# A change to a kernel

A Trainium2 kernel in Tile. Each change is traced through the code before it is run; then its result is given, and at the end why.

## The kernel

This version passes the check below. Parts that the changes do not touch are left out, as marked.

~~~python
from contextlib import ExitStack
import concourse.bass as bass
import concourse.tile as tile
from concourse import mybir
from concourse.bass import ds
from concourse.masks import make_identity
from concourse._compat import with_exitstack
F32 = mybir.dt.float32
BF16 = mybir.dt.bfloat16
I32 = mybir.dt.int32
U16 = mybir.dt.uint16
AF = mybir.ActivationFunctionType
ALU = mybir.AluOpType
AX = mybir.AxisListType
PSUM = bass.MemoryType.PSUM
DRAM = bass.MemoryType.DRAM
DVE = mybir.EngineType.DVE
PE = mybir.EngineType.PE
SP = mybir.EngineType.SP
P = 128
# ... lines 21 to 39 left out
):
    nc = tc.nc
    N, C = x.shape
    E = src.shape[0]
    HC = W.shape[1]
    D = a.shape[0] // 2
    H = HC // D
    HID = W1.shape[1]
    NX = Wg.shape[1]
    KC = C // P
    KH = HID // P
# ... lines 51 to 58 stand in the diff
    T = ND + NC
    HT = T // 3
    TW = HC + 2 * H
    FB = 4
    NPH = -(-NB // FB)
    G = P // 4
# ... lines 65 to 71 stand in the diff
    const = ctx.enter_context(tc.tile_pool(name="const", bufs=1))
    dram = ctx.enter_context(tc.tile_pool(name="scratch", bufs=1, space=DRAM))
    dram4 = ctx.enter_context(tc.tile_pool(name="scratch4", bufs=4, space=DRAM))
    table = dram.tile([N, TW], F32, name="table")
    keys = dram.tile([NWIN, WIN], I32, name="keys")
    by_expert = dram.tile([SPARE + P, RW], F32, name="by_expert")
    ident = const.tile([P, P], F32, name="ident")
    make_identity(nc, ident)
    iota_s = const.tile([P, NS], F32, name="iota_s")
    nc.gpsimd.iota(iota_s, pattern=[[1, NS]], base=0, channel_multiplier=0,
                   allow_small_or_imprecise_dtypes=True)
    iota_r = iota_s[:, :P]
    iota_p = const.tile([P, 1], F32, name="iota_p")
    nc.gpsimd.iota(iota_p, pattern=[[0, 1]], base=0, channel_multiplier=1,
                   allow_small_or_imprecise_dtypes=True)
    slot_of = const.tile([P, NC], F32, name="slot_of")
    nc.gpsimd.iota(slot_of, pattern=[[P, NC]], base=0, channel_multiplier=1,
                   allow_small_or_imprecise_dtypes=True)
    before = const.tile([P, P], F32, name="before")
    nc.vector.tensor_scalar(before, iota_r, iota_p, None, op0=ALU.is_gt)
    ones = const.tile([P, P], F32, name="ones")
    nc.vector.memset(ones, 1.0)
# ... lines 94 to 102 stand in the diff
    src_term = const.tile([P, NB, 2 * H, 3], BF16, name="src_term")
    def rows_of(b):
        return min(P, N - b * P)
    def rsqrt(pool, o, var, name):
        n = list(var.shape)
        ve = pool.tile(n, F32, name=name + "ve")
        nc.vector.tensor_scalar(ve, var, EPS, None, op0=ALU.add)
        gi = pool.tile(n, I32, name=name + "gi")
        nc.vector.tensor_single_scalar(gi, ve.bitcast(I32), 1, op=ALU.logical_shift_right)
        nc.vector.tensor_scalar(gi, gi, -1.0, float(0x5F375A00), op0=ALU.mult, op1=ALU.add)
        g = gi.bitcast(F32)
        sq = pool.tile(n, F32, name=name + "sq")
        for it in range(3):
# ... lines 116 to 303 stand in the diff
        fc = edges.enter_context(tc.tile_pool(name="ffnc", bufs=1))
        fw = edges.enter_context(tc.tile_pool(name="ffnw", bufs=2))
        pfix = edges.enter_context(tc.tile_pool(name="pfix", bufs=1, space=PSUM))
        ps2 = edges.enter_context(tc.tile_pool(name="eps2", bufs=2, space=PSUM))
        pff = edges.enter_context(tc.tile_pool(name="pff", bufs=3, space=PSUM))
# ... lines 309 to 314 stand in the diff
            seen["latest"] = "win"
            nc.gpsimd.indirect_dma_start(
                out=win[b], out_offset=None, in_=keys[:, :],
                in_offset=bass.IndirectOffsetOnAxis(ap=first[:, b:b + 1], axis=1))
        def split(b):
            w = win.pop(b)
# ... lines 321 to 335 left out
        def gather_late(b):
            k = kept[b]
            k["pm"] = ps2.tile([P, 512], F32, name="pm")
# ... lines 339 to 385 left out
            wg = gp.tile([P, HT, TW], F32, name="wg")
# ... lines 387 to 448 left out
        nc.gpsimd.iota(order, pattern=[[-1, NX]], base=NX, channel_multiplier=0,
                       allow_small_or_imprecise_dtypes=True)
        heads = fc.tile([P, NX], F32, name="heads")
        nc.gpsimd.iota(heads, pattern=[[CAP, NX]], base=0, channel_multiplier=0,
                       allow_small_or_imprecise_dtypes=True)
# ... lines 454 to 468 left out
        def normed(v, name):
            xn = fw.tile([P, C], F32, name=name)
            nc.scalar.activation(xn, v[:, :C], AF.Identity, bias=v[:, C:C + 1], scale=v[:, C + 1:C + 2])
            return xn
        def turn(xns):
            pT = pff.tile([P, 512], F32, name="pf")
# ... lines 475 to 479 left out
        def turned(pT, n):
            xT = fw.tile([P, KC, 2 * P], F32, name="xT")
            nc.scalar.copy(xT[:, :, :n * P], pT[:, :KC * n * P].rearrange("p (k t) -> p k t", k=KC))
            return xT
        def hidden(xT, hT, n, js):
            w = n * P
# ... lines 486 to 494 stand in the diff
            bs = blocks_of(k)
            nb = len(bs)
            rr, mom = res[k]["rows"], res[k].pop("mom")
            rsqrt(fw, rr[:, :nb, C + 1], mom[:, :nb, 1], "n2")
            nc.vector.scalar_tensor_tensor(rr[:, :nb, C], mom[:, :nb, 0], -1.0, rr[:, :nb, C + 1],
                                           op0=ALU.mult, op1=ALU.mult)
# ... lines 501 to 509 left out
        def g_hidden(k, i, part):
            if part == 0:
                res[k]["hT", i] = fw.tile([P, KH, 2 * P], F32, name="hT")
            xT = res[k]["xT", i] if part == 0 else res[k].pop(("xT", i))
            hidden(xT, res[k]["hT", i], len(pair_of(k, i)), range(part * KH // 2, (part + 1) * KH // 2))
        def g_logits(k, i):
            w = len(pair_of(k, i)) * P
            hT = res[k].pop(("hT", i))
# ... lines 518 to 524 stand in the diff
            w = len(pair_of(k, i)) * P
            lgT = fw.tile([P, 2 * P], F32, name="lgT")
            nc.scalar.copy(lgT[:, :w], res[k].pop(("plg", i))[:, :w])
            res[k]["lgT", i] = lgT
        def g_fold(k, i):
# ... lines 530 to 536 stand in the diff
            if i == 0:
# ... lines 538 to 544 stand in the diff
            mx = res[k]["mx"] = fw.tile([P, FB], F32, name="mx")
            nc.vector.tensor_reduce(mx[:, :nb], lg, AX.X, ALU.max)
            nc.vector.tensor_sub(lg, lg, mx[:, :nb].unsqueeze(2).to_broadcast([P, nb, NX]))
        def g_exp(k):
            lg = res[k]["lg"][:, :len(blocks_of(k))]
            nc.scalar.activation(lg, lg, AF.Exp)
        def g_choose(k):
            bs = blocks_of(k)
# ... lines 553 to 583 left out
            at = fw.tile([P, FB + 1, NX], F32, name="at")
# ... lines 585 to 590 left out
            place = fw.tile([P, FB], F32, name="place")
            nc.vector.tensor_reduce(place[:, :nb], at[:, :nb], AX.X, ALU.add)
            place_i = res[k]["place"] = fw.tile([P, FB], I32, name="place_i")
# ... lines 594 to 603 left out
        def pad_lists():
            end_i = fw.tile([1, NX], I32, name="end_i")
            nc.vector.tensor_copy(end_i, count[:1])
            for e in range(NX):
                _, eo = nc.values_load_multi_w_load_instructions(
                    end_i[:, e:e + 1], engines=[SP], min_val=0, max_val=SPARE - P,
                    skip_runtime_bounds_check_because="a list holds N rows at most")
                st = nc.sync.dma_start(out=by_expert[ds(eo[0], P), :], in_=blank)
                distinct(st.ins, "rows")
        def tabulate(k, n, last):
# ... lines 614 to 631 left out
            tab_f = fw.tile([1, 2, NMAX], F32, name="tab_f")[:, :, :n]
# ... lines 633 to 635 left out
            nc.vector.tensor_mul(pickd, pickd, shift.unsqueeze(1).to_broadcast([1, n, NX]))
            nc.vector.tensor_reduce(tab_f[:, 1, :], pickd, AX.X, ALU.add)
            nc.vector.tensor_add(tab_f[:, 1, :], tab_f[:, 1, :], iota_s[:1, :n])
            if last:
                spare = fw.tile([1, NMAX], F32, name="spare")[:, :n]
                nc.vector.tensor_scalar(spare, tab_f[:, 1, :], -1.0, float(SPARE // P), op0=ALU.mult, op1=ALU.add)
# ... lines 642 to 653 stand in the diff
                nc.sync.dma_start(out=sr[:, i, :], in_=by_expert[ds(ro[i], P), :])
        def w_xn(k, t0, nt):
            sr = res[k]["sr", t0]
            res[k]["wxn", t0] = [normed(sr[:, i, :], "xnr") for i in range(nt)]
        def w_turn(k, t0, nt):
            res[k]["wpT", t0] = turn(res[k].pop(("wxn", t0)))
        def w_turned(k, t0, nt):
            res[k]["wxT", t0] = turned(res[k].pop(("wpT", t0)), nt)
        def w_hidden(k, t0, nt, part):
            if part == 0:
                res[k]["whT", t0] = fw.tile([P, KH, 2 * P], F32, name="hT")
            xT = res[k]["wxT", t0] if part == 0 else res[k].pop(("wxT", t0))
# ... lines 666 to 678 stand in the diff
                idx = res[k]["idx", t0] = fw.tile([P, 2], I32, name="idx", bufs=4)
                nc.vector.tensor_copy(idx, sr[:, :, C + 3])
            y = res[k]["y", t0, i] = fw.tile([P, C], F32, name="y", bufs=3)
            nc.vector.scalar_tensor_tensor(y, res[k].pop(("py", t0, i))[:, :C], sr[:, i, C + 2:C + 3], sr[:, i, :C],
                                           op0=ALU.mult, op1=ALU.add)
        def w_send(k, t0, i):
            apart("out")
            st = nc.gpsimd.indirect_dma_start(
# ... lines 687 to 695 stand in the diff
            at(u - 6, 24, split, b)
            at(u - 5, 40, gather_late, b)
            at(u - 4, 16, choose, b)
            at(u - 3, 40, spread, b)
            at(u - 1, 26, compare, b)
            at(u, 42, factors, b)
# ... lines 702 to 710 left out
        for k in range(NPH):
            bs = blocks_of(k)
# ... lines 713 to 760 left out
        for _, _, _, fn, args in sorted(plan):
# ... lines 762 to 779 left out
):
    keep = ctx.enter_context(tc.tile_pool(name="keep", bufs=1))
    odd = keep.tile([1, 1], I32, name="odd")
# ... lines 783 to 804 left out
):
    nc = tc.nc
    N, C = x.shape
    E = src.shape[0]
    HC = W.shape[1]
    D = a.shape[0] // 2
    H = HC // D
    HID = W1.shape[1]
    NX = Wg.shape[1]
    KC = C // P
    KH = HID // P
    EPS = 1e-5
    SLOPE = 0.2
    NB = -(-N // P)
    NBP = NB + 1
    EC = -(-E // P)
    G = 4
    NT = -(-((EC * P + NBP * (P - 1)) // P) // G) * G
    DA = D + 1
    TW = H * DA + H
    AW = H * DA
    SW = 2 * H
    NBLK = 4
    cuts = [EC * i // NBLK for i in range(NBLK + 1)]
    const = ctx.enter_context(tc.tile_pool(name="g_const", bufs=1))
    dram = ctx.enter_context(tc.tile_pool(name="g_scratch", bufs=1, space=DRAM))
    table = dram.tile([N, TW], F32, name="table")
    slots = dram.tile([P * NT, 2], I32, name="slots")
    ident = const.tile([P, P], F32, name="ident")
    make_identity(nc, ident)
    iota_r = const.tile([P, P], F32, name="iota_r")
    nc.gpsimd.iota(iota_r, pattern=[[1, P]], base=0, channel_multiplier=0,
                   allow_small_or_imprecise_dtypes=True)
    iota_p = const.tile([P, 1], F32, name="iota_p")
    nc.gpsimd.iota(iota_p, pattern=[[0, 1]], base=0, channel_multiplier=1,
                   allow_small_or_imprecise_dtypes=True)
# ... lines 841 to 854 left out
    def rows_of(b):
        return min(P, N - b * P)
    def norm_of(pool, stats_in, rows, name):
        st = pool.tile([P, len(stats_in), 6], F32, name=name + "st")
        for i, v in enumerate(stats_in):
            nc.vector.bn_stats(st[:rows, i, :], v)
        mv = pool.tile([P, 2], F32, name=name + "mv")
        nc.vector.bn_aggr(mv[:rows], st[:rows].rearrange("p a s -> p (a s)"))
        rs = pool.tile([P, 1], F32, name=name + "rs")
# ... lines 864 to 866 left out
    with ExitStack() as sort:
        sp = sort.enter_context(tc.tile_pool(name="g_sort", bufs=1))
        sw = sort.enter_context(tc.tile_pool(name="g_sortw", bufs=2))
        sps = sort.enter_context(tc.tile_pool(name="g_sortps", bufs=1, space=PSUM))
        def load_edges(name, v, fill):
            t = sp.tile([P, EC], I32, name=name)
            nc.vector.memset(t, fill)
            full = E // EC
            nc.sync.dma_start(out=t[:full, :], in_=v[:full * EC].rearrange("(p c) -> p c", c=EC))
            if E > full * EC:
                nc.sync.dma_start(out=t[full:full + 1, :E - full * EC],
                                  in_=v[full * EC:].rearrange("(p c) -> p c", p=1))
            return t
        src_i = load_edges("src_i", src, NB * P)
        dst_i = load_edges("dst_i", dst, 0)
# ... lines 882 to 886 left out
        nc.vector.tensor_single_scalar(blk_i, src_i, 7, op=ALU.arith_shift_right)
# ... lines 888 to 892 left out
        before = sp.tile([P, P], F32, name="before")
        nc.vector.tensor_scalar(before, iota_r, iota_p, None, op0=ALU.is_gt)
        upto = sp.tile([P, P], F32, name="upto")
        nc.vector.tensor_scalar(upto, iota_r, iota_p, None, op0=ALU.is_ge)
        ones = sp.tile([P, P], F32, name="ones")
        nc.vector.memset(ones, 1.0)
        cnt = sp.tile([P, NBLK, NBP], F32, name="cnt")
# ... lines 900 to 916 left out
        p_all = sps.tile([P, NBP], F32, name="p_all")
        nc.tensor.matmul(p_all, ones, row, start=True, stop=True)
        p_pre = sps.tile([P, NBP], F32, name="p_pre")
        nc.tensor.matmul(p_pre, before, row, start=True, stop=True)
# ... lines 921 to 923 left out
        base = sp.tile([P, NBLK, NBP], F32, name="base")
# ... lines 925 to 937 left out
        nc.gpsimd.iota(iota_t, pattern=[[1, NT]], base=0, channel_multiplier=0,
                       allow_small_or_imprecise_dtypes=True)
        past = sp.tile([NBP, NT], F32, name="past")
        nc.vector.tensor_scalar(past, iota_t, end, None, op0=ALU.is_ge)
        for t0 in range(0, NT, 512):
# ... lines 943 to 946 left out
        slot = sp.tile([P, EC], F32, name="slot")
# ... lines 948 to 973 left out
        cp = sort.enter_context(tc.tile_pool(name="g_projc", bufs=1))
        wp = sort.enter_context(tc.tile_pool(name="g_projw", bufs=3))
        pps = sort.enter_context(tc.tile_pool(name="g_projps", bufs=2, space=PSUM))
        w_sb = cp.tile([P, KC, HC], F32, name="w_sb")
# ... lines 978 to 980 left out
        a_bc = cp.tile([P, 2 * D], F32, name="a_bc")
# ... lines 982 to 987 left out
            xn = wp.tile([P, C], F32, name="xn")
            nc.vector.tensor_scalar(xn[:r], xt[:r], mv[:r, 0:1], rs[:r], op0=ALU.subtract, op1=ALU.mult)
            pT = pps.tile([P, KC, P], F32, name="pT")
            for k in range(KC):
                nc.tensor.transpose(pT[:, k, :r], xn[:r, k * P:(k + 1) * P], ident[:r, :r])
            xT = wp.tile([P, KC, P], F32, name="xT")
            nc.scalar.copy(xT[:, :, :r], pT[:, :, :r])
            pW = pps.tile([P, HC], F32, name="pW")
            for k in range(KC):
                nc.tensor.matmul(pW[:r], xT[:, k, :r], w_sb[:, k, :], start=(k == 0), stop=(k == KC - 1))
            tb = wp.tile([P, TW], F32, name="tb")
# ... lines 999 to 1002 left out
            junk = wp.tile([P, D], F32, name="junk")
# ... lines 1004 to 1014 left out
    wts = ctx.enter_context(tc.tile_pool(name="g_wts", bufs=1))
    w1_sb = wts.tile([P, KC, HID], F32, name="w1_sb")
    nc.sync.dma_start(out=w1_sb, in_=W1.rearrange("(k p) f -> p k f", p=P))
    b1_sb = wts.tile([P, KH], F32, name="b1_sb")
    with nc.allow_non_contiguous_dma(reason="one small load"):
        nc.sync.dma_start(out=b1_sb, in_=b1.rearrange("(j p) -> p j", p=P))
    wg_sb = wts.tile([P, KH, NX], F32, name="wg_sb")
    nc.sync.dma_start(out=wg_sb, in_=Wg.rearrange("(j p) e -> p j e", p=P))
    bg_bc = wts.tile([P, NX], F32, name="bg_bc")
# ... lines 1024 to 1026 left out
    wd_sb = wts.tile([P, KH, NX, C], F32, name="wd_sb")
    for e in range(NX):
        nc.sync.dma_start(out=wd_sb[:, :, e, :], in_=Wd[e].rearrange("(j p) c -> p j c", p=P))
    with ExitStack() as edges:
        gp = edges.enter_context(tc.tile_pool(name="g_gath", bufs=3))
        ep = edges.enter_context(tc.tile_pool(name="g_edge", bufs=2))
# ... lines 1033 to 1037 left out
            wg = gp.tile([P, G, TW], F32, name="wg")
# ... lines 1039 to 1065 left out
            lo = ep.tile([P, G, H], F32, name="lo")
# ... lines 1067 to 1107 left out
        for t0 in range(G, NT + G, G):
# ... lines 1109 to 1137 left out
        fw = ffn.enter_context(tc.tile_pool(name="g_ffnw", bufs=2))
# ... lines 1139 to 1142 left out
        nc.gpsimd.iota(order, pattern=[[-1, NX]], base=NX, channel_multiplier=0,
                       allow_small_or_imprecise_dtypes=True)
        for b0 in range(0, NB, 4):
# ... lines 1146 to 1162 left out
            hT = fw.tile([P, KH, 4 * P], F32, name="hT")
            for j in range(KH):
                ph = q2.tile([P, 4 * P], F32, name="ph")
# ... lines 1166 to 1170 left out
            pl = q1.tile([P, 4, NX], F32, name="pl")
# ... lines 1172 to 1210 left out
                    py = q2.tile([P, 2, C], F32, name="py")
# ... lines 1212 to 1228 left out
    arrays, args = {}, []
# ... lines 1230 to 1233 left out
    for i, (shape, dtype) in enumerate(_OUTS):
# ... lines 1235 to 1241 left out
~~~

## The check

Each version is built for the chip and then run in the instruction-level simulator with its race detector on. The run must end, and the outputs must be finite and agree with the reference within bounds. A version can fail by a data race, a semaphore race, a deadlock, NaN or inf, wrong values, a read of memory that it has not written, or a refusal by the build. The simulator fills memory that was never written with NaN and refuses most reads of bytes that still belong to an earlier tile. Tile gives a tile its slot at its first write; tiles of one tag take their slots in the order in which the code first writes them, while other ready work may be reordered; a deadlock over slots is found when the kernel is built.

## Change 1, to the kernel above

~~~diff
--- before.py
+++ after.py
@@ -51,8 +51,9 @@
     EPS = 1e-5
     SLOPE = 0.2
     NB = -(-N // P)
+    E0 = E // P
     EC = -(-E // P)
-    ES = 1024
+    ES = -(-EC // 16) * 16
     ND, NC, WIN = 14, 4, 40
     NR = WIN - ND
     NS = NC * P
@@ -65,7 +66,6 @@
     RW = C + 4
     CAP = (-(-N // P) + 1) * P
     SPARE = NX * CAP
-    KW = KH + 1
     NMAX = 2 * NX
     SPREAD = 60.0
     NWIN = -(-P * ES // WIN) + 1
@@ -94,9 +94,12 @@
     token = const.tile([P, NB], F32, name="token")
     nc.gpsimd.iota(token, pattern=[[P, NB]], base=0, channel_multiplier=1,
                    allow_small_or_imprecise_dtypes=True)
+    ones_bf = const.tile([P, P], BF16, name="ones_bf")
+    nc.gpsimd.memset(ones_bf, 1.0)
+    bd3 = const.tile([3, NX * C], BF16, name="bd3")
     blank = const.tile([P, RW], F32, name="blank")
-    nc.vector.memset(blank, 0.0)
-    nc.vector.memset(blank[:, RW - 1:], float(N))
+    nc.gpsimd.memset(blank, 0.0)
+    nc.gpsimd.memset(blank[:, RW - 1:], float(N))
     first = const.tile([P, NB], I32, name="first")
     base = const.tile([P, NB], F32, name="base")
     stop = const.tile([P, NB], F32, name="stop")
@@ -116,188 +119,21 @@
             nc.vector.tensor_mul(sq, g, g)
             nc.vector.scalar_tensor_tensor(sq, sq, -0.5, ve, op0=ALU.mult, op1=ALU.mult)
             nc.vector.scalar_tensor_tensor(o if it == 2 else g, sq, 1.5, g, op0=ALU.add, op1=ALU.mult)
-    with ExitStack() as pre:
-        sp = pre.enter_context(tc.tile_pool(name="sort", bufs=1))
-        wp = pre.enter_context(tc.tile_pool(name="projw", bufs=3))
-        gpool = pre.enter_context(tc.tile_pool(name="projg", bufs=2))
-        sps = pre.enter_context(tc.tile_pool(name="sortps", bufs=1, space=PSUM))
-        pps = pre.enter_context(tc.tile_pool(name="projps", bufs=2, space=PSUM))
-        def load_edges(name, v, fill):
-            t = sp.tile([P, EC], I32, name=name)
-            nc.vector.memset(t, fill)
-            full = E // EC
-            nc.sync.dma_start(out=t[:full, :], in_=v[:full * EC].rearrange("(p c) -> p c", c=EC))
-            if E > full * EC:
-                nc.sync.dma_start(out=t[full:full + 1, :E - full * EC],
-                                  in_=v[full * EC:].rearrange("(p c) -> p c", p=1))
-            return t
-        src_i = load_edges("src_i", src, NB * P)
-        dst_i = load_edges("dst_i", dst, 0)
-        w_sb = sp.tile([P, KC, TW], F32, name="w_sb")
-        nc.scalar.dma_start(out=w_sb[:, :, :HC], in_=W.rearrange("(k p) c -> p k c", p=P))
-        bias = sp.tile([P, TW], F32, name="bias")
-        nc.scalar.dma_start(out=bias[:, :HC], in_=Wb.partition_broadcast(P))
-        a_bc = sp.tile([P, 2 * D], F32, name="a_bc")
-        nc.scalar.dma_start(out=a_bc, in_=a.partition_broadcast(P))
-        keya = sp.tile([P, ES], I32, name="keya")
-        keyb = sp.tile([P, ES], I32, name="keyb")
-        nc.vector.memset(keya[:, EC:], 0x43FFE000)
-        nc.vector.tensor_scalar(keya[:, :EC], src_i, 13, 0x40000000,
-                                op0=ALU.logical_shift_left, op1=ALU.bitwise_or)
-        nc.vector.tensor_tensor(keya[:, :EC], keya[:, :EC], dst_i, op=ALU.bitwise_or)
-        mark = sp.tile([P, NB], I32, name="mark")
-        nc.gpsimd.iota(mark, pattern=[[1, NB]], base=0, channel_multiplier=0)
-        nc.vector.tensor_scalar(mark, mark, 20, 0x400FFFFF,
-                                op0=ALU.logical_shift_left, op1=ALU.bitwise_or)
-        nmark = sp.tile([P, NB], F32, name="nmark")
-        nc.vector.tensor_scalar(nmark, mark.bitcast(F32), -1.0, None, op0=ALU.mult)
-        bal = sp.tile([P, NB], F32, name="bal")
-        raw = sp.tile([P, EC], F32, name="raw")
-        nc.vector.tensor_copy(raw.bitcast(I32), keya[:, :EC])
-        for b in range(NB):
-            junk = wp.tile([P, EC], F32, name="sgn", bufs=1)
-            nc.scalar.activation(junk, raw, AF.Sign, bias=nmark[:, b:b + 1], accum_out=bal[:, b:b + 1])
-        cur, nxt = keya.bitcast(F32), keyb.bitcast(F32)
-        half = 1
-        while half < ES:
-            d, flip = half, True
-            while d:
-                v = cur.rearrange("p (n s d) -> p n s d", s=2, d=d)
-                o = nxt.rearrange("p (n s d) -> p n s d", s=2, d=d)
-                lo, hi = v[:, :, 0, :], v[:, :, 1, ::-1] if flip else v[:, :, 1, :]
-                olo, ohi = o[:, :, 0, :], o[:, :, 1, ::-1] if flip else o[:, :, 1, :]
-                nc.vector.tensor_tensor(olo, lo, hi, op=ALU.min)
-                nc.vector.tensor_tensor(ohi, lo, hi, op=ALU.max)
-                cur, nxt = nxt, cur
-                d, flip = d // 2, False
-            half *= 2
-        flat = keys.rearrange("n w -> (n w)")
-        nc.sync.dma_start(out=flat[:P * ES].rearrange("(p c) -> p c", c=ES), in_=cur.bitcast(I32))
-        tail = sp.tile([1, NWIN * WIN - P * ES], I32, name="tail")
-        nc.vector.memset(tail, 0x43FFE000)
-        nc.sync.dma_start(out=flat[P * ES:].rearrange("(p c) -> p c", p=1), in_=tail)
-        pos = sp.tile([P, NB + 1], F32, name="pos")
-        nc.vector.memset(pos[:, :1], 0.0)
-        nc.vector.tensor_scalar(pos[:, 1:], bal, -0.5, 0.5 * EC, op0=ALU.mult, op1=ALU.add)
-        row0 = sp.tile([P, 1], F32, name="row0")
-        nc.vector.tensor_scalar(row0, iota_p, float(ES), None, op0=ALU.mult)
-        nc.vector.tensor_scalar(first, pos[:, :NB], row0, None, op0=ALU.add)
-        cnt = sp.tile([P, NB], F32, name="cnt")
-        nc.vector.tensor_sub(cnt, pos[:, 1:], pos[:, :NB])
-        over = sp.tile([P, NB], F32, name="over")
-        nc.vector.tensor_scalar(over, cnt, float(-ND), 0.0, op0=ALU.add, op1=ALU.max)
-        p_bas = sps.tile([P, NB], F32, name="p_bas")
-        nc.tensor.matmul(p_bas, before, over, start=True, stop=True)
-        nc.vector.tensor_copy(base, p_bas)
-        nc.vector.tensor_add(stop, base, over)
-        p_all = sps.tile([P, NB], F32, name="p_all")
-        nc.tensor.matmul(p_all, ones, over, start=True, stop=True)
-        bad = sp.tile([P, 3], F32, name="bad")
-        junk1 = sp.tile([P, NB], F32, name="junk1")
-        nc.vector.tensor_scalar(junk1, cnt, float(WIN), None, op0=ALU.is_gt, op1=ALU.max,
-                                accum_out=bad[:, 0:1])
-        nc.vector.tensor_scalar(junk1, p_all, float(NS), None, op0=ALU.is_gt, op1=ALU.max,
-                                accum_out=bad[:, 1:2])
-        junk2 = sp.tile([P, D], F32, name="junk2")
-        for h in range(H):
-            for j, av in ((HC + h, a_bc[:, D:]), (HC + H + h, a_bc[:, :D])):
-                for k in range(KC):
-                    nc.vector.scalar_tensor_tensor(junk2, w_sb[:, k, h * D:(h + 1) * D], 1.0, av,
-                                                   op0=ALU.mult, op1=ALU.mult,
-                                                   accum_out=w_sb[:, k, j:j + 1])
-                nc.vector.scalar_tensor_tensor(junk2, bias[:, h * D:(h + 1) * D], 1.0, av,
-                                               op0=ALU.mult, op1=ALU.mult, accum_out=bias[:, j:j + 1])
-        sq = sp.tile([P, KC, H], F32, name="sq")
-        nc.vector.tensor_mul(sq, w_sb[:, :, HC:HC + H], w_sb[:, :, HC:HC + H])
-        p_sq = sps.tile([P, H], F32, name="p_sq")
-        for k in range(KC):
-            nc.tensor.matmul(p_sq, ones, sq[:, k, :], start=(k == 0), stop=(k == KC - 1))
-        top = sp.tile([P, H], F32, name="top")
-        nc.scalar.activation(top, p_sq, AF.Sqrt, scale=1.001 * C)
-        nc.vector.tensor_add(bias[:, HC + H:], bias[:, HC + H:], bias[:, HC:HC + H])
-        nc.vector.tensor_add(bias[:, HC + H:], bias[:, HC + H:], top)
-        nc.vector.tensor_scalar(bias[:, HC:HC + H], top, -1.0, None, op0=ALU.mult)
-        nc.vector.tensor_scalar(junk1[:, :H], top, SPREAD / 2, None, op0=ALU.is_gt, op1=ALU.max,
-                                accum_out=bad[:, 2:3])
-        p_bad = sps.tile([1, 3], F32, name="p_bad")
-        nc.tensor.matmul(p_bad, ones[:, :1], bad, start=True, stop=True)
-        odd_f = sp.tile([1, 1], F32, name="odd_f")
-        nc.vector.tensor_reduce(odd_f, p_bad, AX.X, ALU.max)
-        nc.vector.tensor_scalar(odd, odd_f, 0.0, None, op0=ALU.is_gt)
-        GB = 7
-        z_all = sp.tile([P, NB, H], F32, name="z_all")
-        for b0 in range(0, NB, GB):
-            bs = range(b0, min(NB, b0 + GB))
-            nb = len(bs)
-            xg = gpool.tile([P, GB, C], F32, name="xg")
-            full = [b for b in bs if rows_of(b) == P]
-            nf = len(full)
-            if nf < nb:
-                nc.vector.memset(xg[:, nf:nb], 0.0)
-                r = rows_of(bs[-1])
-                nc.sync.dma_start(out=xg[:r, nf, :], in_=x[bs[-1] * P:bs[-1] * P + r, :])
-            nc.sync.dma_start(out=xg[:, :nf], in_=x[b0 * P:(b0 + nf) * P, :].rearrange("(t p) c -> p t c", p=P))
-            mv = gpool.tile([P, GB, 2], F32, name="mv")
-            for i in range(nb):
-                st = wp.tile([P, 6], F32, name="st")
-                nc.vector.bn_stats(st, xg[:, i, :])
-                nc.vector.bn_aggr(mv[:, i, :], st)
-            rs = gpool.tile([P, GB], F32, name="rs")
-            rsqrt(gpool, rs[:, :nb], mv[:, :nb, 1], "n1")
-            tb = gpool.tile([P, GB, TW], F32, name="tb")
-            for i, b in enumerate(bs):
-                xn = wp.tile([P, C], F32, name="xn")
-                nc.vector.tensor_scalar(xn, xg[:, i, :], mv[:, i, 0:1], rs[:, i:i + 1],
-                                        op0=ALU.subtract, op1=ALU.mult)
-                pT = pps.tile([P, KC, P], F32, name="pT")
-                for k in range(KC):
-                    nc.tensor.transpose(pT[:, k, :], xn[:, k * P:(k + 1) * P], ident)
-                xT = wp.tile([P, KC, P], F32, name="xT")
-                nc.scalar.copy(xT, pT)
-                pW = pps.tile([P, TW], F32, name="pW")
-                for k in range(KC):
-                    nc.tensor.matmul(pW, xT[:, k, :], w_sb[:, k, :], start=(k == 0), stop=(k == KC - 1))
-                nc.vector.tensor_add(tb[:, i, :], pW, bias)
-            nc.vector.tensor_copy(z_all[:, b0:b0 + nb, :], tb[:, :nb, HC + H:])
-            nc.scalar.activation(tb[:, :nb, HC + H:], tb[:, :nb, HC:HC + H], AF.Exp, scale=SLOPE)
-            nc.scalar.activation(tb[:, :nb, HC:HC + H], tb[:, :nb, HC:HC + H], AF.Exp)
-            nc.scalar.dma_start(out=table[b0 * P:(b0 + nf) * P, :].rearrange("(t p) c -> p t c", p=P), in_=tb[:, :nf])
-            if nf < nb:
-                nc.scalar.dma_start(out=table[bs[-1] * P:bs[-1] * P + r, :], in_=tb[:r, nf, :])
-        fac = sp.tile([P, NB, 2, H], F32, name="fac")
-        nc.vector.tensor_scalar(fac[:, :, 0, :], z_all, 1.0 - SLOPE, 0.0, op0=ALU.mult, op1=ALU.min)
-        nc.vector.tensor_scalar(fac[:, :, 1, :], z_all, SLOPE - 1.0, 0.0, op0=ALU.mult, op1=ALU.min)
-        facf = fac.rearrange("p b a h -> p b (a h)")
-        nc.scalar.activation(facf, facf, AF.Exp)
+    def thirds(o, v, pool, name):
+        piece = pool.tile([3, v.shape[-1]], BF16, name=name, bufs=1)
         for i in range(3):
-            nc.vector.tensor_copy(src_term[:, :, :, i], facf)
+            nc.vector.tensor_copy(piece, v)
+            if i == 0:
+                nc.vector.tensor_scalar(o, piece, ident[:3, 0:1], None, op0=ALU.mult)
+            else:
+                nc.vector.scalar_tensor_tensor(o, piece, ident[:3, i:i + 1], o, op0=ALU.mult, op1=ALU.add)
             if i < 2:
-                nc.vector.tensor_sub(facf, facf, src_term[:, :, :, i])
-        nc.sync.dma_start(out=by_expert[SPARE:, :], in_=blank)
-    wts = ctx.enter_context(tc.tile_pool(name="wts", bufs=1))
-    w1_sb = wts.tile([P, KC, HID], F32, name="w1_sb")
-    nc.sync.dma_start(out=w1_sb, in_=W1.rearrange("(k p) f -> p k f", p=P))
-    b1_sb = wts.tile([P, KH], F32, name="b1_sb")
-    wg_sb = wts.tile([P, KH, G], F32, name="wg_sb")
-    nc.vector.memset(wg_sb, 0.0)
-    with nc.allow_non_contiguous_dma(reason="small loads"):
-        nc.sync.dma_start(out=b1_sb, in_=b1.rearrange("(j p) -> p j", p=P))
-        nc.sync.dma_start(out=wg_sb[:, :, :NX], in_=Wg.rearrange("(j p) e -> p j e", p=P))
-    bg_bc = wts.tile([P, NX], F32, name="bg_bc")
-    nc.sync.dma_start(out=bg_bc, in_=bg.partition_broadcast(P))
-    wd_sb = wts.tile([P, NX * KW * C], F32, name="wd_sb")
-    wdv = wd_sb.rearrange("p (e j c) -> p e j c", e=NX, c=C)
-    for e in range(NX):
-        nc.sync.dma_start(out=wdv[:, e, :KH, :], in_=Wd[e].rearrange("(j p) c -> p j c", p=P))
-    nc.sync.dma_start(out=wdv[:, :, KH, :], in_=bd.partition_broadcast(P))
-    top_row = wts.tile([P, P], F32, name="top_row")
-    nc.vector.tensor_scalar(top_row, iota_p.to_broadcast([P, P]), 0.0, None, op0=ALU.is_equal)
-    fold = wts.tile([P, NX], F32, name="fold")
-    nc.vector.memset(fold, 0.0)
-    for g in range(4):
-        nc.vector.tensor_add(fold, fold, ident[:, g * G:g * G + NX])
+                nc.vector.tensor_sub(v, v, piece)
     with ExitStack() as edges:
         edges.enter_context(tc.manual_schedule())
+        plan = []
+        def at(slot, place, fn, *args):
+            plan.append((slot, place, len(plan), fn, args))
         kp = edges.enter_context(tc.tile_pool(name="keyp", bufs=2))
         gp = edges.enter_context(tc.tile_pool(name="gath", bufs=6))
         ep = edges.enter_context(tc.tile_pool(name="edge", bufs=2))
@@ -309,6 +145,286 @@
         fix = pfix.tile([P, 512], F32, name="fix")
         iota_ps = fix[:, :P]
         nc.vector.tensor_copy(iota_ps, iota_r)
+        pre = ExitStack()
+        sp = pre.enter_context(tc.tile_pool(name="sort", bufs=1))
+        wp = pre.enter_context(tc.tile_pool(name="projw", bufs=3))
+        gpool = pre.enter_context(tc.tile_pool(name="projg", bufs=4))
+        def early(t, fn, *args):
+            at((t - TG) / TS, 0, fn, *args)
+        TG, TS = 108.0, 1.7
+        def load_edges(name, v, fill):
+            t = sp.tile([P, ES], I32, name=name)
+            nc.gpsimd.memset(t[:, E0:], fill)
+            nc.sync.dma_start(out=t[:, :E0], in_=v[:E0 * P].rearrange("(p c) -> p c", c=E0))
+            return t
+        src_i = load_edges("src_i", src, 0x1FFF)
+        dst_i = load_edges("dst_i", dst, 0)
+        if E > E0 * P:
+            with nc.allow_non_contiguous_dma(reason="under 128 edges"):
+                for t, v in ((src_i, src), (dst_i, dst)):
+                    nc.sync.dma_start(out=t[:E - E0 * P, E0:E0 + 1],
+                                      in_=v[E0 * P:].rearrange("(p c) -> p c", c=1))
+        w_sb = sp.tile([P, KC, TW], F32, name="w_sb")
+        nc.scalar.dma_start(out=w_sb[:, :, :HC], in_=W.rearrange("(k p) c -> p k c", p=P))
+        a_bc = sp.tile([P, 2 * D], F32, name="a_bc")
+        nc.scalar.dma_start(out=a_bc, in_=a.partition_broadcast(P))
+        bias = sp.tile([P, TW], F32, name="bias")
+        nc.scalar.dma_start(out=bias[:, :HC], in_=Wb.partition_broadcast(P))
+        key0 = src_i
+        keya = sp.tile([P, ES], F32, name="keya")
+        keyb = sp.tile([P, ES], F32, name="keyb")
+        key_f = key0.bitcast(F32)
+        flat = keys.rearrange("n w -> (n w)")
+        tail = sp.tile([1, NWIN * WIN - P * ES], I32, name="tail")
+        nc.gpsimd.memset(tail, 0x43FFE000)
+        mark = sp.tile([P, NB], I32, name="mark")
+        nc.gpsimd.iota(mark, pattern=[[1, NB]], base=0, channel_multiplier=0)
+        nmark = sp.tile([P, NB], F32, name="nmark")
+        bal = sp.tile([P, NB], F32, name="bal")
+        pos = sp.tile([P, NB + 1], F32, name="pos")
+        nc.gpsimd.memset(pos[:, :1], 0.0)
+        bad = sp.tile([P, 3], F32, name="bad")
+        junk1 = sp.tile([P, NB], F32, name="junk1")
+        def make_keys():
+            nc.vector.tensor_scalar(key0, src_i, 13, 0x40000000,
+                                    op0=ALU.logical_shift_left, op1=ALU.bitwise_or)
+            nc.vector.tensor_tensor(key0, key0, dst_i, op=ALU.bitwise_or)
+        def make_marks():
+            nc.vector.tensor_scalar(mark, mark, 20, 0x400FFFFF,
+                                    op0=ALU.logical_shift_left, op1=ALU.bitwise_or)
+            nc.vector.tensor_scalar(nmark, mark.bitcast(F32), -1.0, None, op0=ALU.mult)
+        def rank(b):
+            junk = wp.tile([P, EC], BF16, name="sgn", bufs=1)
+            nc.scalar.activation(junk, key_f[:, :EC], AF.Sign, bias=nmark[:, b:b + 1],
+                                 accum_out=bal[:, b:b + 1])
+        def exchange(v, o, d, flip):
+            g = 2 * d
+            n = ES // g * g
+            pairs, stays = [], []
+            if n:
+                a4 = v[:, :n].rearrange("p (n s d) -> p n s d", s=2, d=d)
+                b4 = o[:, :n].rearrange("p (n s d) -> p n s d", s=2, d=d)
+                hi = [t[:, :, 1, ::-1] if flip else t[:, :, 1, :] for t in (a4, b4)]
+                pairs.append((a4[:, :, 0, :], hi[0], b4[:, :, 0, :], hi[1]))
+            r = ES - n
+            if r > d:
+                lo0, lo1 = (n + g - r, n + d) if flip else (n, n + r - d)
+                hi = [t[:, n + d:n + r] for t in (v, o)]
+                if flip:
+                    hi = [t[:, ::-1] for t in hi]
+                pairs.append((v[:, lo0:lo1], hi[0], o[:, lo0:lo1], hi[1]))
+                stays = [(n, lo0), (lo1, n + d)]
+            elif r:
+                stays = [(n, ES)]
+            for lo, hi, olo, ohi in pairs:
+                nc.vector.tensor_tensor(olo, lo, hi, op=ALU.min)
+                nc.vector.tensor_tensor(ohi, lo, hi, op=ALU.max)
+            for c0, c1 in stays:
+                if c1 > c0:
+                    nc.vector.tensor_copy(o[:, c0:c1], v[:, c0:c1])
+        steps = []
+        half = 1
+        while half < ES:
+            d, flip = half, True
+            while d:
+                steps.append((d, flip))
+                d, flip = d // 2, False
+            half *= 2
+        bufs = [key_f] + [keyb if i % 2 == 0 else keya for i in range(len(steps))]
+        def keep_keys():
+            nc.sync.dma_start(out=flat[:P * ES].rearrange("(p c) -> p c", c=ES),
+                              in_=bufs[-1].bitcast(I32))
+            nc.sync.dma_start(out=flat[P * ES:].rearrange("(p c) -> p c", p=1), in_=tail)
+        def starts():
+            nc.vector.tensor_scalar(pos[:, 1:], bal, -0.5, 0.5 * EC, op0=ALU.mult, op1=ALU.add)
+            row0 = sp.tile([P, 1], F32, name="row0")
+            nc.vector.tensor_scalar(row0, iota_p, float(ES), None, op0=ALU.mult)
+            nc.vector.tensor_scalar(first, pos[:, :NB], row0, None, op0=ALU.add)
+            cnt = sp.tile([P, NB], F32, name="cnt")
+            nc.vector.tensor_sub(cnt, pos[:, 1:], pos[:, :NB])
+            over = sp.tile([P, NB], F32, name="over")
+            nc.vector.tensor_scalar(over, cnt, float(-ND), 0.0, op0=ALU.add, op1=ALU.max)
+            p_bas = ps2.tile([P, 512], F32, name="pm")
+            nc.tensor.matmul(p_bas[:, :NB], before, over, start=True, stop=True)
+            nc.tensor.matmul(p_bas[:, NB:2 * NB], ones, over, start=True, stop=True)
+            nc.vector.tensor_copy(base, p_bas[:, :NB])
+            nc.vector.tensor_add(stop, base, over)
+            nc.vector.tensor_scalar(junk1, cnt, float(WIN), None, op0=ALU.is_gt, op1=ALU.max,
+                                    accum_out=bad[:, 0:1])
+            nc.vector.tensor_scalar(junk1, p_bas[:, NB:2 * NB], float(NS), None, op0=ALU.is_gt, op1=ALU.max,
+                                    accum_out=bad[:, 1:2])
+        def judge():
+            p_bad = ps2.tile([P, 512], F32, name="pm")
+            nc.tensor.matmul(p_bad[:1, :3], ones[:, :1], bad, start=True, stop=True)
+            odd_f = sp.tile([1, 1], F32, name="odd_f")
+            nc.vector.tensor_reduce(odd_f, p_bad[:1, :3], AX.X, ALU.max)
+            nc.vector.tensor_scalar(odd, odd_f, 0.0, None, op0=ALU.is_gt)
+        bias3 = sp.tile([3, TW], BF16, name="bias3")
+        sq = sp.tile([P, KC, H], F32, name="sq")
+        top = sp.tile([P, H], F32, name="top")
+        junk2 = sp.tile([P, D], F32, name="junk2")
+        def columns(k):
+            v = bias if k == KC else w_sb[:, k, :]
+            for h in range(H):
+                for j, av in ((HC + h, a_bc[:, D:]), (HC + H + h, a_bc[:, :D])):
+                    nc.vector.scalar_tensor_tensor(junk2, v[:, h * D:(h + 1) * D], 1.0, av,
+                                                   op0=ALU.mult, op1=ALU.mult, accum_out=v[:, j:j + 1])
+        def bound():
+            nc.vector.tensor_mul(sq, w_sb[:, :, HC:HC + H], w_sb[:, :, HC:HC + H])
+            p_sq = ps2.tile([P, 512], F32, name="pm")
+            for k in range(KC):
+                nc.tensor.matmul(p_sq[:, :H], ones, sq[:, k, :], start=(k == 0), stop=(k == KC - 1))
+            nc.scalar.activation(top, p_sq[:, :H], AF.Sqrt, scale=1.001 * C)
+        def bias_rows():
+            nc.vector.tensor_add(bias[:, HC + H:], bias[:, HC + H:], bias[:, HC:HC + H])
+            nc.vector.tensor_add(bias[:, HC + H:], bias[:, HC + H:], top)
+            nc.vector.tensor_scalar(bias[:, HC:HC + H], top, -1.0, None, op0=ALU.mult)
+            nc.vector.tensor_scalar(junk1[:, :H], top, SPREAD / 2, None, op0=ALU.is_gt, op1=ALU.max,
+                                    accum_out=bad[:, 2:3])
+            thirds(bias3, bias[:3], sp, "bias_p")
+        GB = 7
+        z_all = sp.tile([P, NB, H], F32, name="z_all")
+        node = {}
+        def load_x(b0):
+            nb = min(NB, b0 + GB) - b0
+            xg = node["xg", b0] = gpool.tile([P, GB, C], F32, name="xg")
+            nf = nb if rows_of(b0 + nb - 1) == P else nb - 1
+            if nf < nb:
+                nc.gpsimd.memset(xg[:, nf:nb], 0.0)
+                b = b0 + nf
+                nc.sync.dma_start(out=xg[:rows_of(b), nf, :], in_=x[b * P:b * P + rows_of(b), :])
+            nc.sync.dma_start(out=xg[:, :nf], in_=x[b0 * P:(b0 + nf) * P, :].rearrange("(t p) c -> p t c", p=P))
+        def stats(b):
+            b0, i = b - b % GB, b % GB
+            if i == 0:
+                node["mv", b0] = gpool.tile([P, GB, 2], F32, name="mv")
+            st = wp.tile([P, 6], F32, name="st")
+            nc.vector.bn_stats(st, node["xg", b0][:, i, :])
+            nc.vector.bn_aggr(node["mv", b0][:, i, :], st)
+        def scales(b0):
+            nb = min(NB, b0 + GB) - b0
+            mv = node["mv", b0]
+            rs = node["rs", b0] = gpool.tile([P, GB], F32, name="rs")
+            nm = node["nm", b0] = gpool.tile([P, GB], F32, name="nm")
+            rsqrt(gpool, rs[:, :nb], mv[:, :nb, 1], "n1")
+            nc.vector.scalar_tensor_tensor(nm[:, :nb], mv[:, :nb, 0], -1.0, rs[:, :nb],
+                                           op0=ALU.mult, op1=ALU.mult)
+        def n_xn(b):
+            b0, i = b - b % GB, b % GB
+            xn = node["xn", b] = wp.tile([P, C], F32, name="xn")
+            nc.scalar.activation(xn, node["xg", b0][:, i, :], AF.Identity,
+                                 bias=node["nm", b0][:, i:i + 1], scale=node["rs", b0][:, i:i + 1])
+        def n_turn(b):
+            pT = node["pT", b] = ps2.tile([P, 512], F32, name="pm")
+            xn = node.pop(("xn", b))
+            for k in range(KC):
+                nc.tensor.transpose(pT[:, k * P:(k + 1) * P], xn[:, k * P:(k + 1) * P], ident)
+        def n_turned(b):
+            xT = node["xT", b] = wp.tile([P, KC * P], F32, name="xT")
+            nc.scalar.copy(xT, node.pop(("pT", b))[:, :KC * P])
+        def n_project(b):
+            pW = node["pW", b] = pff.tile([P, 512], F32, name="pf")
+            xT = node.pop(("xT", b))
+            nc.tensor.matmul(pW[:, :TW], ones_bf[:3, :], bias3, start=True, stop=False)
+            for k in range(KC):
+                nc.tensor.matmul(pW[:, :TW], xT[:, k * P:(k + 1) * P], w_sb[:, k, :],
+                                 start=False, stop=(k == KC - 1))
+        def n_row(b):
+            b0, i = b - b % GB, b % GB
+            if i == 0:
+                node["tb", b0] = gpool.tile([P, GB, TW], F32, name="tb", bufs=2)
+            nc.scalar.copy(node["tb", b0][:, i, :], node.pop(("pW", b))[:, :TW])
+        def n_store(b, n):
+            b0, i = b - b % GB, b % GB
+            tb = node["tb", b0][:, i:i + n]
+            nc.vector.tensor_copy(z_all[:, b:b + n, :], tb[:, :, HC + H:])
+            nc.scalar.activation(tb[:, :, HC + H:], tb[:, :, HC:HC + H], AF.Exp, scale=SLOPE)
+            nc.scalar.activation(tb[:, :, HC:HC + H], tb[:, :, HC:HC + H], AF.Exp)
+            r = rows_of(b + n - 1)
+            nf = n if r == P else n - 1
+            if nf:
+                nc.sync.dma_start(out=table[b * P:(b + nf) * P, :].rearrange("(t p) c -> p t c", p=P), in_=tb[:, :nf])
+            if nf < n:
+                nc.sync.dma_start(out=table[(b + nf) * P:(b + nf) * P + r, :], in_=tb[:r, nf, :])
+        fac = sp.tile([P, NB, 2, H], F32, name="fac")
+        facf = fac.rearrange("p b a h -> p b (a h)")
+        def node_factors():
+            nc.vector.tensor_scalar(fac[:, :, 0, :], z_all, 1.0 - SLOPE, 0.0, op0=ALU.mult, op1=ALU.min)
+            nc.vector.tensor_scalar(fac[:, :, 1, :], z_all, SLOPE - 1.0, 0.0, op0=ALU.mult, op1=ALU.min)
+            nc.scalar.activation(facf, facf, AF.Exp)
+        def node_terms():
+            for i in range(3):
+                nc.vector.tensor_copy(src_term[:, :, :, i], facf)
+                if i < 2:
+                    nc.vector.tensor_sub(facf, facf, src_term[:, :, :, i])
+        early(0, make_marks)
+        for k in range(KC):
+            early(0.1, columns, k)
+        early(0.2, bound)
+        early(0.3, columns, KC)
+        early(0.4, bias_rows)
+        early(6, make_keys)
+        for i, (d, flip) in enumerate(steps):
+            early(8 + 1.55 * i, exchange, bufs[i], bufs[i + 1], d, flip)
+        t1 = 8 + 1.55 * len(steps)
+        early(t1, keep_keys)
+        for b in range(NB):
+            early(8.5 + 1.55 * b, rank, b)
+        early(t1 - 1, starts)
+        early(t1 + 4, judge)
+        early(60, lambda: nc.sync.dma_start(out=by_expert[SPARE:, :], in_=blank))
+        for b in range(NB):
+            b0 = b - b % GB
+            e = min(NB, b0 + GB) - 1
+            t_st = 5 + 1.75 * b
+            if b == b0:
+                early(max(0.05, t_st - 8), load_x, b0)
+            early(t_st, stats, b)
+            if b == e:
+                early(t_st + 0.2, scales, b0)
+            t = 5 + 1.75 * e + 2.5 + 1.75 * (b - b0)
+            early(t, n_xn, b)
+            early(t + 0.5, n_turn, b)
+            early(t + 1.0, n_turned, b)
+            early(t + 2.3, n_project, b)
+            early(t + 3.0, n_row, b)
+            if b == b0 + 3:
+                early(t + 3.1, n_store, b0, 4)
+            if b == e and b > b0 + 3:
+                early(t + 3.1, n_store, b0 + 4, b - b0 - 3)
+        early(TG + 0.2, node_factors)
+        early(TG + 0.4, node_terms)
+        def weights():
+            pre.close()
+            wts = edges.enter_context(tc.tile_pool(name="wts", bufs=1))
+            wt["w1"] = wts.tile([P, KC, HID], F32, name="w1_sb")
+            nc.sync.dma_start(out=wt["w1"], in_=W1.rearrange("(k p) f -> p k f", p=P))
+            wt["b1"] = wts.tile([P, KH], F32, name="b1_sb")
+            wt["wg"] = wts.tile([P, KH, G], F32, name="wg_sb")
+            nc.vector.memset(wt["wg"], 0.0)
+            with nc.allow_non_contiguous_dma(reason="small loads"):
+                nc.sync.dma_start(out=wt["b1"], in_=b1.rearrange("(j p) -> p j", p=P))
+                nc.sync.dma_start(out=wt["wg"][:, :, :NX], in_=Wg.rearrange("(j p) e -> p j e", p=P))
+            wt["bg"] = wts.tile([P, NX], F32, name="bg_bc")
+            nc.sync.dma_start(out=wt["bg"], in_=bg.partition_broadcast(P))
+            wt["wd"] = wts.tile([P, NX * KH * C], F32, name="wd_sb")
+            wt["fold"] = wts.tile([P, NX], F32, name="fold")
+            nc.vector.memset(wt["fold"], 0.0)
+            for g in range(4):
+                nc.vector.tensor_add(wt["fold"], wt["fold"], ident[:, g * G:g * G + NX])
+        def expert_weights(e):
+            wdv = wt["wd"].rearrange("p (e j c) -> p e j c", e=NX, c=C)
+            nc.sync.dma_start(out=wdv[:, e], in_=Wd[e].rearrange("(j p) c -> p j c", p=P))
+        def expert_bias():
+            v = fw.tile([P, KH, 2 * P], F32, name="hT").rearrange("p j t -> p (j t)")[:3, :NX * C]
+            nc.sync.dma_start(out=v, in_=bd.rearrange("e c -> (e c)").partition_broadcast(3))
+            wt["v"] = v
+        wt = {}
+        at(1, 80, weights)
+        at(1, 81, expert_bias)
+        at(3, 81, lambda: thirds(bd3, wt["v"], fw, "bd_p"))
+        for e in range(NX):
+            at(3 + e, 80, expert_weights, e)
         win, kept, rows, own, sums, res = {}, {}, {}, {}, {}, {}
         def window(b):
             win[b] = kp.tile([P, WIN], I32, name="win")
@@ -486,9 +602,9 @@
             for j in js:
                 ph = pff.tile([P, 512], F32, name="pf")
                 for k in range(KC):
-                    nc.tensor.matmul(ph[:, :w], w1_sb[:, k, j * P:(j + 1) * P], xT[:, k, :w],
+                    nc.tensor.matmul(ph[:, :w], wt["w1"][:, k, j * P:(j + 1) * P], xT[:, k, :w],
                                      start=(k == 0), stop=(k == KC - 1))
-                nc.scalar.activation(hT[:, j, :w], ph[:, :w], AF.Gelu, bias=b1_sb[:, j:j + 1])
+                nc.scalar.activation(hT[:, j, :w], ph[:, :w], AF.Gelu, bias=wt["b1"][:, j:j + 1])
         def blocks_of(k):
             return range(k * FB, min(NB, (k + 1) * FB))
         def g_norm(k):
@@ -518,7 +634,7 @@
             plg = pff.tile([P, 512], F32, name="pf")
             for j in range(KH):
                 g = j % 4
-                nc.tensor.matmul(plg[g * G:(g + 1) * G, :w], wg_sb[:, j, :], hT[:, j, :w],
+                nc.tensor.matmul(plg[g * G:(g + 1) * G, :w], wt["wg"][:, j, :], hT[:, j, :w],
                                  start=(j < 4), stop=(j >= KH - 4), tile_position=(0, g * G))
             res[k]["plg", i] = plg
         def g_logits_out(k, i):
@@ -530,7 +646,7 @@
             lgT = res[k].pop(("lgT", i))
             pl = pff.tile([P, 512], F32, name="pf")
             for n, _ in enumerate(pair_of(k, i)):
-                nc.tensor.matmul(pl[:, n * NX:(n + 1) * NX], lgT[:, n * P:(n + 1) * P], fold, start=True, stop=True)
+                nc.tensor.matmul(pl[:, n * NX:(n + 1) * NX], lgT[:, n * P:(n + 1) * P], wt["fold"], start=True, stop=True)
             res[k]["pl", i] = pl
         def g_bias(k, i):
             n = len(pair_of(k, i))
@@ -538,7 +654,7 @@
                 res[k]["lg"] = fw.tile([P, FB, NX], F32, name="lg")
             nc.vector.tensor_add(res[k]["lg"][:, 2 * i:2 * i + n],
                                  res[k].pop(("pl", i))[:, :n * NX].rearrange("p (b e) -> p b e", e=NX),
-                                 bg_bc.unsqueeze(1).to_broadcast([P, n, NX]))
+                                 wt["bg"].unsqueeze(1).to_broadcast([P, n, NX]))
         def g_max(k):
             nb = len(blocks_of(k))
             lg = res[k]["lg"][:, :nb]
@@ -642,12 +758,14 @@
                 nc.vector.tensor_mul(spare, spare, past[:, :, NX])
                 nc.vector.tensor_add(tab_f[:, 1, :], tab_f[:, 1, :], spare)
                 nc.vector.tensor_scalar(tab_f[:, 0, :], tab_f[:, 0, :], float(NX - 1), None, op0=ALU.min)
-            tab = res[k]["tab"] = fw.tile([1, 2, NMAX], I32, name="tab")
-            nc.vector.tensor_scalar(tab[:, 0, :n], tab_f[:, 0, :], float(KW * C), None, op0=ALU.mult)
-            nc.vector.tensor_scalar(tab[:, 1, :n], tab_f[:, 1, :], float(P), None, op0=ALU.mult)
+            who = res[k]["who"] = fw.tile([1, NMAX, 2], I32, name="who")
+            nc.vector.tensor_scalar(who[:, :n, 0], tab_f[:, 0, :], float(KH * C), None, op0=ALU.mult)
+            nc.vector.tensor_scalar(who[:, :n, 1], tab_f[:, 0, :], float(C), None, op0=ALU.mult)
+            where = res[k]["where"] = fw.tile([1, NMAX], I32, name="where")
+            nc.vector.tensor_scalar(where[:, :n], tab_f[:, 1, :], float(P), None, op0=ALU.mult)
         def w_load(k, t0, nt):
             _, ro = nc.values_load_multi_w_load_instructions(
-                res[k]["tab"][0:1, 1, t0:t0 + nt], engines=[SP], min_val=0, max_val=SPARE,
+                res[k]["where"][0:1, t0:t0 + nt], engines=[SP], min_val=0, max_val=SPARE,
                 skip_runtime_bounds_check_because="a tile of a list, or the spare tile")
             sr = res[k]["sr", t0] = fw.tile([P, 2, RW], F32, name="sr", bufs=4)
             for i in range(nt):
@@ -666,13 +784,19 @@
             hidden(xT, res[k]["whT", t0], nt, range(part * KH // 2, (part + 1) * KH // 2))
         def w_expert(k, t0, i):
             hT = res[k]["whT", t0]
+            who = res[k]["who"]
+            reason = "an expert's number, at most NX - 1"
             _, wo = nc.values_load_multi_w_load_instructions(
-                res[k]["tab"][0:1, 0, t0 + i:t0 + i + 1], engines=[PE], min_val=0, max_val=(NX - 1) * KW * C,
-                skip_runtime_bounds_check_because="an expert's number, at most NX - 1")
+                who[0:1, t0 + i, 0:1], engines=[PE], min_val=0, max_val=(NX - 1) * KH * C,
+                skip_runtime_bounds_check_because=reason)
+            _, bo = nc.values_load_multi_w_load_instructions(
+                who[0:1, t0 + i, 1:2], engines=[PE], min_val=0, max_val=(NX - 1) * C,
+                skip_runtime_bounds_check_because=reason)
             py = res[k]["py", t0, i] = pff.tile([P, 512], F32, name="pf")
-            for j in range(KW):
-                nc.tensor.matmul(py[:, :C], hT[:, j, i * P:(i + 1) * P] if j < KH else top_row,
-                                 wd_sb[:, ds(wo[0] + j * C, C)], start=(j == 0), stop=(j == KW - 1))
+            nc.tensor.matmul(py[:, :C], ones_bf[:3, :], bd3[:, ds(bo[0], C)], start=True, stop=False)
+            for j in range(KH):
+                nc.tensor.matmul(py[:, :C], hT[:, j, i * P:(i + 1) * P],
+                                 wt["wd"][:, ds(wo[0] + j * C, C)], start=False, stop=(j == KH - 1))
         def w_out(k, t0, i):
             sr = res[k]["sr", t0]
             if i == 0:
@@ -687,9 +811,6 @@
                 out=out[:, :], out_offset=bass.IndirectOffsetOnAxis(ap=res[k]["idx", t0][:, i:i + 1], axis=0),
                 in_=res[k].pop(("y", t0, i)), in_offset=None, bounds_check=N - 1, oob_is_err=False)
             distinct(st.ins, "out")
-        plan = []
-        def at(slot, place, fn, *args):
-            plan.append((slot, place, len(plan), fn, args))
         for b in range(NB):
             u = 3 * b
             at(u - 9, 46, window, b)
~~~

### Trace

1. Hunks in order, without judgement.
- `ES` goes from 1024 to `-(-EC // 16) * 16`, and `E0 = E // P` is new. This touches `keys`, `NWIN` and the sort tiles.
- `KW` is gone. `ones_bf` and `bd3` are added in `const`. `blank` is now filled by gpsimd.
- The `pre` block (sort, projection, factors) and the weights after it are removed. `thirds` is added, and `plan`/`at` move up.
- A large block adds the pools `sort`, `projw` and `projg` inside `edges`, the `early` scheduler, `exchange`, the node functions, `weights`, `expert_weights` and `expert_bias`. PSUM use moves to tags `pm` and `pf`.
- `w1_sb`, `b1_sb`, `wg_sb`, `fold` and `bg_bc` become `wt[...]` entries.
- `tab` is split into `who` and `where`. `w_expert` reads two registers and starts its group with a `bd3` matmul.
- The old `plan`/`at` definitions go.

2. Edge loading. `t[:, E0:]` is filled, `t[:, :E0]` arrives by DMA, and the remaining `E - E0 * P` edges go to column E0, one per partition. Does the padding key match the old one? `0x1FFF << 13 | 0x40000000` = 0x43FFE000, the constant used in `tail`. The fill and the column-E0 DMA overlap on tracked tiles, so Tile orders them. Every column of both tiles has a writer.

3. `make_keys` writes `key0`, which is `src_i` itself. The shift reads and writes the same elements, then ORs `dst_i`. `bufs[0]` is `key_f` and the outputs are `keyb`, `keya`, `keyb`, and so on. No step writes `key0`, so `rank` may read it at any time after `make_keys`. `rank` counts `key_f[:, :EC]`, and `pos` uses `0.5 * EC`, which agrees.

4. Does the network sort a length that is not a power of two? Take ES = 640, half = 512, flip: g = 1024, n = 0, r = 640 > 512. `lo0 = 1024 - 640 = 384` and `lo1 = 512`. hi is 512..639 reversed, so 384 pairs with 639 and 511 with 512, which is i against g-1-i. The stay is (0, 384). Next d = 256 without flip: n = 512, r = 128 < 256, stay (512, 640). At d = 128: g = 256, n = 512, r = 128, which is not > 128, again a stay. At d = 64: n = 640 and r = 0. Every comparator puts the maximum at the higher index, so absent elements behave as +inf at the end. All columns of `o` are written. The sort holds.

5. `starts`: `first = pos + row * ES` matches the row pitch in `keep_keys`. `NWIN * WIN` is at least P*ES + WIN, so a window read stays inside, and `tail` fills the rest.

6. Bias through the PE. `thirds` builds three BF16 rows: row i keeps piece i through `ident[:3, i:i + 1]`. `ones_bf[:3, :]` has K = 3 and sums them. The group opens with `start=True` and the later matmuls use `start=False`, so the bits that the first matmul sets make them add. `bias[:, :HC]` comes from a partition broadcast and the other columns are computed from values that are equal on every row, so the rows of `bias[:3]` are equal. `columns(KC)` (0.3) and `bias_rows` (0.4) come before `n_project`. No fault here.

7. Order now comes from `sorted(plan)` under `manual_schedule`. Does each producer sort before its consumer? `early(t)` gives the slot (t - 108) / 1.7.
- `make_keys`: 6 gives -60.0. Exchange 0: 8 gives -58.8.
- `node_factors` 0.118 and `node_terms` 0.235 both precede `weights` at slot 1, which closes `pre`.
- `t1 = 8 + 1.55 * len(steps)`.

8. The value of `len(steps)` depends on ES. For ES in 513..1024, `half` takes 1, 2, ..., 512, and the counts 1+2+...+10 make 55. For ES at most 512 they make 45. E is not printed. The old code used 1024 columns where EC at or below 512 would have needed only 512, so EC above 512 is likely. `ND = 14` plus `NC * P` = 512 spare slots per block also suits about 16 edges per partition and block. With 40 blocks that gives EC near 625, and N must stay below 8192 for the 13-bit field.

9. With 55 steps: t1 = 8 + 85.25 = 93.25.
- The last exchange, i = 54: t = 91.7, slot -9.59.
- `starts`: t = 92.25, slot -9.26.
- `keep_keys`: t = 93.25, slot -14.75 / 1.7 = -8.68.
- `window(0)`: `at(u - 9, 46, window, b)` with u = 0, slot -9.

The tuple compares the slot first, so the order is `starts` (-9.26), `window(0)` (-9), `keep_keys` (-8.68). `window(0)` issues the indirect DMA with `in_=keys[:, :]` before either store into `flat` has been traced. Before the change, the stores into `keys` stood in the `pre` block, ahead of every plan entry.

10. Can another line close this? The only printed writers of `keys` are the two DMAs in `keep_keys`. A dependency on a write is recorded only if that write is traced earlier, so this read gets none, and the later store waits for the read. `window(1)` at slot -6 is ordered properly. With 45 steps t1 = 77.75, slot -17.8, and the order would be right. Lines 762 to 779, the body around the plan loop, are left out.

11. Other order checks with NB = 40. `rank(39)`: 8.5 + 60.45 = 68.95, before `starts`. The last group: t = 5 + 68.25 + 2.5 + 7 = 82.75, `n_store` at 85.85, slot -13.0. `judge` at 97.25 is slot -6.3, before `pre.close()`.

12. `xg` has four buffers; group 28's load reuses group 0's slot at t = 46, and group 0's last `n_xn` is at 5 + 10.5 + 2.5 + 10.5 = 28.5. `tb` has two; group 14 row 0 comes well after group 0's store. `pm` in `n_turn` is released by `n_turned` 0.5 later, and `pf` by `n_row`. No slot cycle appears.

13. `expert_bias` takes an `hT` slot at (1, 81), used at (3, 81) by `thirds`. The weights are loaded over slots 3 + e. `who` and `where` are both written in `tabulate` before `w_load` and `w_expert`. `(NX - 1) * KH * C` matches the new `wd` size without the KW row.

14. Weighing. The arithmetic changes, the network, the bias rows and the pool closing hold. The first fault met is `window(0)` reading `keys` ahead of `keep_keys`, whenever the sort has 55 steps. It is certain on every schedule, since the plan order is fixed. It would appear as a read of DRAM that nothing has written. The doubt lies in E, which is not printed, and in the left-out plan loop.

Verdict before the run: it reads memory that it has not written, or goes out of bounds (chance of passing: 36 in 100).

### Result

The version read memory that it had not written, or went out of bounds.

~~~text
RuntimeError: Attempt to read data for DRAM tensor keys_67 accessed memory that's uninitialized
~~~

## Trying a fix

Step 9 of the trace found this: the uninitialized `keys_67` is `keys`, read by `window(0)` at slot -9 while `keep_keys` is traced at -8.68, assuming 55 steps. A repair must trace both stores after the last exchange and before that read; only their time needs moving.

~~~diff
--- before.py
+++ after.py
@@ -368,5 +368,5 @@
             early(8 + 1.55 * i, exchange, bufs[i], bufs[i + 1], d, flip)
         t1 = 8 + 1.55 * len(steps)
-        early(t1, keep_keys)
+        early(t1 - 1, keep_keys)
         for b in range(NB):
             early(8.5 + 1.55 * b, rank, b)
~~~

With 55 steps `keep_keys` moves to slot -9.26, after the last exchange at -9.59 and before `window(0)` at -9. It ties with `starts` and was appended first, so the order is fixed. The stores still wait for `keyb` and `tail`, and the read now waits for the stores. No tile or space is added. The risk lies in later faults that the stopped run never reached, such as slots, races or values in the FFN part. Chance of passing: 80 in 100.

The patched version read memory that it had not written, or went out of bounds.

~~~text
RuntimeError: Attempt to read data for sbuf tensor src_term_95 (id: 20) accessed memory that's uninitialized
~~~

### A second try, on top of the first

The run shows that the fault on `keys` is gone and a second one of the same kind now shows. The message names `src_term_95`, which is `src_term`. Its printed writes are in `node_terms`, planned by `early(TG + 0.4, node_terms)`: slot 0.4 / 1.7 = 0.235, after `node_factors` at 0.118. `factors(0)` is planned at slot 0, place 42, and other work of block 0 from slot -9. The reading line is left out; likely it is in `factors` or in an earlier step of block 0, so it is traced before the first write. The removed `pre` block wrote `src_term` ahead of all plan entries. A repair must place both functions after the last `n_store`, which completes `z_all`, and before every likely reader. With the 40 blocks assumed by the trace, tying them to that store's time does so wherever in block 0 the reader stands.

~~~diff
--- before.py
+++ after.py
@@ -393,6 +393,6 @@
             if b == e and b > b0 + 3:
                 early(t + 3.1, n_store, b0 + 4, b - b0 - 3)
-        early(TG + 0.2, node_factors)
-        early(TG + 0.4, node_terms)
+        early(t + 3.2, node_factors)
+        early(t + 3.4, node_terms)
         def weights():
             pre.close()
~~~

After the loop `t` belongs to the last block, whose `n_store` stands at `t + 3.1`. With the 40 blocks assumed by the trace, the two functions land at slots -12.97 and -12.85, after the last write to `z_all` and before block 0's work from -9. `fac` is still live and no tile is added. The risk is a third fault behind this one, or a block count that moves the last store past an early reader. Chance of passing: 80 in 100.

The patched version passed the check.

The runs bear out both moves: the first, run alone, removed the fault on `keys`, and with the second added the check passed. The second was not tested without the first, and the patched version was not run on a chip. They cure the order by putting writers ahead of readers and keep the change. The second move, to -12.85 under the assumed 40 blocks, is earlier than a reader at slot 0 would need; a slot just before 0 would be another place if `factors(0)` is the first reader. Which function reads `src_term` remains a guess at left-out lines.

## Why change 1 failed

Under `sorted(plan)` the slot decides which access is traced first, and Tile gives a read a dependency on a write only if that write is traced before it. Before the change the setup stood in the `pre` block, ahead of the plan, so no computed time could put it behind a reader. The same rule covers `src_term`: its writer has to be planned before its first reader and after the last write to `z_all`. A chip would be harmed too (not run): the gather would fetch whatever DRAM held and use it as keys.

The trace in hindsight. The forecast of a read of unwritten memory was right. Steps 9 and 10 decided it; the slots -9.59, -9.26 and -8.68 recount correctly, as do 55 steps and step 11's -13.0. One statement is too wide: step 8 gives 45 steps for ES at most 512, but that holds only for ES in 257..512, and a smaller ES has fewer steps (36 for 129..256). This does not touch the verdict, since fewer steps only move `keep_keys` earlier.

Step 8 also rested on a guess about EC, since E is not printed. The error supports it: `keep_keys` lands after -9 only if t1 exceeds 92.7, which 45 steps (77.75) do not reach.

Step 7 placed `node_terms` at 0.235 but compared it only with `weights`, not with `factors(0)` at slot 0 or other early work of block 0. The run after the first try showed that `src_term` was indeed read too early, a second fault that the trace missed.

To carry over. When straight-line setup is moved into a list sorted by computed times, compare the place of each read in the sorted order with the places of the writes of the bytes it reads, for every step count and block count the shapes allow. Every such write whose value the read needs has to come first.
